# Sandwich kernel (TTT attention + SwiGLU): x loads and output stores reissued as one DMA per chunk, load ranges re-split, FFN weight preparation moved to later steps

A Trainium2 kernel in raw Bass, reviewed for correctness before it was run.

## The reference

~~~python
import numpy as np
import jax
import jax.numpy as jnp
def _softmax(x, axis=-1):
    return jax.nn.softmax(x, axis=axis)
def _gelu(x):
    return jax.nn.gelu(x, approximate=True)
def _silu(x):
    return jax.nn.silu(x)
def _sigmoid(x):
    return jax.nn.sigmoid(x)
def _layernorm(x, axis=-1, eps=1e-05):
    m = jnp.mean(x, axis=axis, keepdims=True)
    v = jnp.var(x, axis=axis, keepdims=True)
    return (x - m) / jnp.sqrt(v + eps)
def _scatter_add(tgt, idx, src, axis=0):
    return tgt.at[idx].add(src)
def _segment_sum(src, seg, n):
    return jax.ops.segment_sum(src, seg, n)
kernel_name = 'mk_sandwich_d1_jaxref_r8_a57384'
def setup_inputs(seed: int=0):
    np.random.seed(seed)
    _w = jnp.asarray
    def _L0_attn_setup():
        import jax, jax.numpy as jnp
        import numpy as np
        B, S, D = (8, 256, 128)
        key = jax.random.key(seed)
        k1, k2, k3, k4 = jax.random.split(key, 4)
        x = jax.random.normal(k1, (B, S, D), dtype=jnp.float32)
        W0 = jax.random.normal(k2, (D, D), dtype=jnp.float32) / jnp.sqrt(jnp.float32(D))
        Wkv = jax.random.normal(k3, (2 * D, D), dtype=jnp.float32) / jnp.sqrt(jnp.float32(D))
        bkv = jax.random.normal(k4, (2 * D,), dtype=jnp.float32) * 0.01
        eta = jnp.float32(0.1)
        return {'x': x, 'W0': W0, 'Wkv': Wkv, 'bkv': bkv, 'eta': eta}
    _L0_attn_in = _L0_attn_setup()
    def _L0_ffn_setup():
        import jax, jax.numpy as jnp
        import numpy as np
        DIM = 128
        HIDDEN = 384
        SCALE = 1.0 / 127.0
        def _dequant(w_int, dtype):
            return w_int.astype(dtype) * jnp.asarray(SCALE, dtype)
        key = jax.random.key(seed)
        k_x, k_g, k_u, k_d = jax.random.split(key, 4)
        x = jax.random.normal(k_x, (4, 256, DIM), dtype=jnp.float32)
        w_gate = jax.random.randint(k_g, (HIDDEN, DIM), -127, 128, dtype=jnp.int32)
        w_up = jax.random.randint(k_u, (HIDDEN, DIM), -127, 128, dtype=jnp.int32)
        w_down = jax.random.randint(k_d, (DIM, HIDDEN), -127, 128, dtype=jnp.int32)
        return {'x': x, 'w_gate': w_gate, 'w_up': w_up, 'w_down': w_down}
    _L0_ffn_in = _L0_ffn_setup()
    _d = {'L0_attn_x': _L0_attn_in['x'], 'L0_attn_W0': _L0_attn_in['W0'], 'L0_attn_Wkv': _L0_attn_in['Wkv'], 'L0_attn_bkv': _L0_attn_in['bkv'], 'L0_attn_eta': _L0_attn_in['eta'], 'L0_ffn_w_gate': _L0_ffn_in['w_gate'], 'L0_ffn_w_up': _L0_ffn_in['w_up'], 'L0_ffn_w_down': _L0_ffn_in['w_down']}
    _x0 = _d['L0_attn_x']
    _d['L0_attn_x'] = jax.random.normal(jax.random.fold_in(jax.random.key(seed), 1), (16, 256, 128), dtype=_x0.dtype)
    del _x0
    return _d
def reference(L0_attn_x, L0_attn_W0, L0_attn_Wkv, L0_attn_bkv, L0_attn_eta, L0_ffn_w_gate, L0_ffn_w_up, L0_ffn_w_down):
    def _L0_attn_ref(x, W0, Wkv, bkv, eta):
        import jax, jax.numpy as jnp
        import numpy as np
        B, S, D = (8, 256, 128)
        b, s, d = x.shape
        v = jnp.einsum('bsd,ed->bse', x, Wkv[d:, :]) + bkv[d:]
        scale = 2.0 / (b * d)
        def step(W, inp):
            xt, vt = inp
            y = xt @ W.T
            err = y - vt
            gW = scale * (err.T @ xt)
            return (W - eta * gW, y)
        xs = jnp.swapaxes(x, 0, 1)
        vs = jnp.swapaxes(v, 0, 1)
        _, ys = jax.lax.scan(step, W0, (xs, vs))
        return jnp.swapaxes(ys, 0, 1)
    def _L0_ffn_ref(x, w_gate, w_up, w_down):
        import jax, jax.numpy as jnp
        import numpy as np
        DIM = 128
        HIDDEN = 384
        SCALE = 1.0 / 127.0
        def _dequant(w_int, dtype):
            return w_int.astype(dtype) * jnp.asarray(SCALE, dtype)
        wg = _dequant(w_gate, x.dtype)
        wu = _dequant(w_up, x.dtype)
        wd = _dequant(w_down, x.dtype)
        gate = jnp.einsum('bsd,hd->bsh', x, wg)
        up = jnp.einsum('bsd,hd->bsh', x, wu)
        h = jax.nn.silu(gate) * up
        return jnp.einsum('bsh,dh->bsd', h, wd)
    x = L0_attn_x
    x = x + _layernorm(_L0_attn_ref(_layernorm(x, axis=-1), L0_attn_W0, L0_attn_Wkv, L0_attn_bkv, L0_attn_eta), axis=-1)
    x = x + _layernorm(_L0_ffn_ref(_layernorm(x, axis=-1), L0_ffn_w_gate, L0_ffn_w_up, L0_ffn_w_down), axis=-1)
    return x
_drawn_inputs = setup_inputs
def setup_inputs(seed=0):
    import zlib
    import numpy as np
    out = dict(_drawn_inputs(seed))
    spreads = {}
    factors = {'L0_attn_bkv': 64.0}
    for name, (base, spread) in spreads.items():
        noise = np.random.default_rng([zlib.crc32(name.encode()), seed]).standard_normal(out[name].shape)
        drawn = base * np.exp(spread * noise) if base else spread * noise
        out[name] = jnp.asarray(drawn.astype(out[name].dtype))
    for name, factor in factors.items():
        out[name] = (out[name] * factor).astype(out[name].dtype)
    return out
~~~

## The kernel before

This version passed the check below.

~~~python
from contextlib import ExitStack
import concourse.bass as bass
from concourse import mybir
F32 = mybir.dt.float32
F32R = mybir.dt.float32r
I32 = mybir.dt.int32
ALU = mybir.AluOpType
ACT = mybir.ActivationFunctionType
AX_X = mybir.AxisListType.X
def ttt_swiglu_kernel(nc, x, w0, wkv, bkv, eta, w_gate, w_up, w_down, out):
    BATCH, SEQ, D = x.shape
    HIDDEN = w_gate.shape[0]
    P = 128
    assert D == P and P % BATCH == 0 and HIDDEN % P == 0
    TS = P // BATCH
    CHUNKS = SEQ // TS
    GC = 2
    GROUPS = CHUNKS // GC
    HT = HIDDEN // P
    RING = 3
    assert TS == 8 and HT == 3 and CHUNKS % GC == 0
    EPS = 1e-5
    QSCALE = 1.0 / 127.0
    INV_SQRT_D = float(D) ** -0.5
    NSQ_COLS = P - 2 * BATCH
    MSQ_AT = 2 * BATCH
    HALF = P // 2
    LOADS = [(0, GC), (GC, 4 * GC), (4 * GC, CHUNKS)]
    with ExitStack() as ctx:
        def sb(name, shape, dt=F32):
            return ctx.enter_context(nc.sbuf_tensor(name, shape, dt))
        def psum(name, shape):
            return ctx.enter_context(nc.psum_tensor(name, shape, F32))
        def sem(name):
            return ctx.enter_context(nc.semaphore(name))
        X = sb("X", [P, CHUNKS, D])
        mean_var = sb("mean_var", [P, RING, GC, 2])
        neg_mean = sb("neg_mean", [P, CHUNKS])
        neg_mean_scaled = sb("neg_mean_scaled", [P, CHUNKS])
        rstd1 = sb("rstd1", [P, CHUNKS])
        shift1 = sb("shift1", [P, CHUNKS])
        raw_stats = sb("raw_stats", [P, RING, GC, 6])
        ident = sb("ident", [P, P])
        center = sb("center", [P, P])
        mask_m = sb("mask_m", [P, GC, P])
        mask_n = sb("mask_n", [P, GC, P])
        eps_col = sb("eps_col", [P, GC])
        neg_half = sb("neg_half", [P, GC])
        table_probe = sb("table_probe", [P, GC])
        eta_col = sb("eta_col", [P, 1])
        neg_c = sb("neg_c", [P, 1])
        w0_rows = sb("w0_rows", [P, D])
        wv_rows = sb("wv_rows", [P, D])
        bias = sb("bias", [P, D])
        bias_mean = sb("bias_mean", [P, 1])
        bias_hi = sb("bias_hi", [P, D], F32R)
        bias_lo = sb("bias_lo", [P, D], F32R)
        bias_parts = sb("bias_parts", [P, D], F32R)
        half_ones = sb("half_ones", [P, P], F32R)
        half_ones_f = sb("half_ones_f", [P, P])
        UT = sb("UT", [P, D])
        WvT = sb("WvT", [P, D])
        gate_i = sb("gate_i", [P, HT, D], I32)
        up_i = sb("up_i", [P, HT, D], I32)
        down_i = sb("down_i", [P, HIDDEN], I32)
        gate_f = sb("gate_f", [P, HT, D])
        up_f = sb("up_f", [P, HT, D])
        down_f = sb("down_f", [P, HIDDEN])
        gateT = sb("gateT", [P, HT, P], F32R)
        upT = sb("upT", [P, HT, P], F32R)
        downT = sb("downT", [P, HT, D])
        xn = [sb(f"xn{k}", [P, GC, D]) for k in range(RING)]
        XT = [sb(f"XT{k}", [P, GC, P]) for k in range(RING)]
        TT = [sb(f"TT{k}", [P, GC, P]) for k in range(RING)]
        M = sb("M", [P, GC, P])
        N = sb("N", [P, GC, P])
        Nsq = sb("Nsq", [P, GC, P])
        Qs = sb("Qs", [P, GC, HALF])
        R = sb("R", [P, D])
        E = sb("E", [P, D])
        y = [sb(f"y{k}", [P, GC, D]) for k in range(RING)]
        xn3 = sb("xn3", [P, GC, D])
        x3hi = sb("x3hi", [P, GC * P], F32R)
        x3lo = sb("x3lo", [P, GC * P], F32R)
        silu = [sb(f"silu{t}", [P, GC * P]) for t in range(HT)]
        h = [sb(f"h{t}", [P, GC, P]) for t in range(HT)]
        squares = {i: sb(f"squares{i}", [P, GC, D]) for i in (2, 3, 4)}
        var1 = [sb(f"var1_{k}", [P, GC]) for k in range(RING)]
        meansq = {i: [sb(f"meansq{i}_{k}", [P, GC]) for k in range(RING)] for i in (2, 3, 4)}
        meansq_eps = {i: [sb(f"meansq_eps{i}_{k}", [P, GC]) for k in range(RING)] for i in (2, 3, 4)}
        rstd = {i: [sb(f"rstd{i}_{k}", [P, GC]) for k in range(RING)] for i in (2, 3, 4)}
        ps_tgn = psum("ps_tgn", [P, 4, P])
        ps_pq = psum("ps_pq", [P, 4, P])
        ps_chain = psum("ps_chain", [P, 4, P])
        ps_y = [psum(f"ps_y{j}", [P, 4, P]) for j in range(GC)]
        ps_gate = psum("ps_gate", [P, 4, P])
        ps_up = psum("ps_up", [P, 4, P])
        ps_down = psum("ps_down", [P, 4, P])
        x_loaded = [sem(f"x_loaded{i}") for i in range(len(LOADS))]
        attn_params_loaded = sem("attn_params_loaded")
        ffn_params_loaded = sem("ffn_params_loaded")
        stored = sem("stored")
        consts = sem("consts")
        scaled = sem("scaled")
        setup_psum = sem("setup_psum")
        u_updated = sem("u_updated")
        wv_ready = sem("wv_ready")
        ffn_psum = sem("ffn_psum")
        ffn_float = sem("ffn_float")
        ffn_ready = sem("ffn_ready")
        raw_done, mean_done = sem("raw_done"), sem("mean_done")
        neg_mean_done = sem("neg_mean_done")
        var1_done, rstd1_done, shift1_done = sem("var1_done"), sem("rstd1_done"), sem("shift1_done")
        xn_done = sem("xn_done")
        xt_psum, xt_done = sem("xt_psum"), sem("xt_done")
        gram_psum, m_done, n_done = sem("gram_psum"), sem("m_done"), sem("n_done")
        nsq_psum, nsq_done = sem("nsq_psum"), sem("nsq_done")
        im_done = sem("im_done")
        p_psum, p_added = sem("p_psum"), sem("p_added")
        q_psum, q_done = sem("q_psum"), sem("q_done")
        qq_psum, t_done = sem("qq_psum"), sem("t_done")
        r_psum, r_done = sem("r_psum"), sem("r_done")
        e_psum, e_done = sem("e_psum"), sem("e_done")
        du_psum = sem("du_psum")
        y_psum, y_done = sem("y_psum"), sem("y_done")
        sq_done = {i: sem(f"sq{i}_done") for i in (2, 3, 4)}
        sq_eps_done = {i: sem(f"sq{i}_eps_done") for i in (2, 3, 4)}
        rstd_done = {i: sem(f"rstd{i}_done") for i in (2, 3, 4)}
        x2_done, xn3_done = sem("x2_done"), sem("xn3_done")
        xn3_psum, x3hi_done, x3lo_done = sem("xn3_psum"), sem("x3hi_done"), sem("x3lo_done")
        gate_psum, up_psum = sem("gate_psum"), sem("up_psum")
        silu_done, h_done = sem("silu_done"), sem("h_done")
        down_psum = sem("down_psum")
        out_done = sem("out_done")
        def has(b, off):
            return not isinstance(b, int) or 0 <= b + off < GROUPS
        def at(b, value):
            return isinstance(b, int) and b == value
        def reached(eng, semaphore, value):
            if not isinstance(value, int) or value > 0:
                eng.wait_ge(semaphore, value)
        def run_steps(eng, step, ahead, behind):
            first_full, last_full = behind, GROUPS - 1 - ahead
            rounds = (last_full - first_full + 1) // RING
            for b in range(-ahead, first_full):
                step(b, b % RING)
            with eng.Fori(0, rounds) as i:
                for s in range(RING):
                    step(i * RING + (first_full + s), (first_full + s) % RING)
            for b in range(first_full + RING * rounds, GROUPS + behind):
                step(b, b % RING)
        x_rows = x.rearrange("b (n t) d -> t b n d", t=TS)
        out_rows = out.rearrange("b (n t) d -> t b n d", t=TS)
        block = ctx.enter_context(nc.Block())
        @block.sync
        def _(sp):
            def load_x(i):
                first, end = LOADS[i]
                for t in range(TS):
                    sp.dma_start(X[BATCH * t:BATCH * (t + 1), first:end, :],
                                 x_rows[t, :, first:end, :]).then_inc(x_loaded[i], 16)
            load_x(0)
            sp.dma_start(eta_col[:], eta.partition_broadcast(P)).then_inc(attn_params_loaded, 16)
            sp.dma_start(w0_rows[:], w0).then_inc(attn_params_loaded, 16)
            sp.dma_start(wv_rows[:], wkv[D:2 * D, :]).then_inc(attn_params_loaded, 16)
            sp.dma_start(bias[:], bkv[0, D:2 * D].partition_broadcast(P)).then_inc(attn_params_loaded, 16)
            load_x(1)
            sp.dma_start(gate_i[:], w_gate.rearrange("(t p) d -> p t d", p=P)).then_inc(ffn_params_loaded, 16)
            sp.dma_start(up_i[:], w_up.rearrange("(t p) d -> p t d", p=P)).then_inc(ffn_params_loaded, 16)
            sp.dma_start(down_i[:], w_down).then_inc(ffn_params_loaded, 16)
            load_x(2)
            with sp.Fori(0, GROUPS) as g:
                sp.wait_ge(out_done, g * GC + GC)
                for t in range(TS):
                    sp.dma_start(out_rows[t, :, bass.ds(g * GC, GC), :],
                                 X[BATCH * t:BATCH * (t + 1), bass.ds(g * GC, GC), :]).then_inc(stored, 16)
            sp.wait_ge(stored, 16 * TS * GROUPS)
        @block.gpsimd
        def _(pool):
            g = nc.gpsimd
            g.memset(ident[:], 0.0).then_inc(consts, 1)
            g.memset(mask_m[:], 1.0).then_inc(consts, 1)
            g.memset(mask_n[:], 1.0).then_inc(consts, 1)
            g.memset(eps_col[:], EPS).then_inc(consts, 1)
            g.memset(neg_half[:], -0.5).then_inc(consts, 1)
            g.memset(Nsq[:, :, NSQ_COLS:P], 0.0).then_inc(consts, 1)
            g.memset(half_ones_f[:], 2.0 / P).then_inc(consts, 1)
            pool.wait_ge(consts, 7)
            g.affine_select(out=ident[:], in_=ident[:], compare_op=ALU.not_equal, fill=1.0, base=0,
                            pattern=[[-1, P]], channel_multiplier=1).then_inc(consts, 1)
            v = mask_m[:].rearrange("p c (j i) -> p c j i", i=BATCH)
            g.affine_select(out=v, in_=v, compare_op=ALU.is_gt, fill=0.0, base=0,
                            pattern=[[0, GC], [BATCH, TS], [0, BATCH]], channel_multiplier=-1).then_inc(consts, 1)
            v = mask_n[:].rearrange("p c (j i) -> p c j i", i=BATCH)
            g.affine_select(out=v, in_=v, compare_op=ALU.is_ge, fill=0.0, base=-BATCH,
                            pattern=[[0, GC], [-BATCH, TS], [0, BATCH]], channel_multiplier=1).then_inc(consts, 1)
            def inverse_root(i, c, k):
                pool.wait_ge(sq_done[i], c * GC + GC)
                g.tensor_tensor(meansq_eps[i][k][:], meansq[i][k][:], eps_col[:], ALU.add).then_inc(sq_eps_done[i], 1)
                pool.wait_ge(sq_eps_done[i], c + 1)
                g.tensor_tensor(rstd[i][k][:], meansq_eps[i][k][:], neg_half[:], ALU.pow).then_inc(rstd_done[i], 1)
            def step(b, k):
                k1, k2 = (k - 1) % RING, (k - 2) % RING
                if has(b, -1):
                    inverse_root(2, b - 1, k1)
                if has(b, 3):
                    a = b + 3
                    cols = bass.ds(a * GC, GC)
                    pool.wait_ge(mean_done, a * GC + GC)
                    g.tensor_tensor(var1[k][:], mean_var[:, k, :, 1], eps_col[:], ALU.add).then_inc(var1_done, 1)
                    pool.wait_ge(var1_done, a + 1)
                    g.tensor_tensor(rstd1[:, cols], var1[k][:], neg_half[:], ALU.pow).then_inc(rstd1_done, 1)
                    pool.wait_ge(rstd1_done, a + 1)
                    pool.wait_ge(neg_mean_done, 2 * a + 2)
                    g.tensor_tensor(shift1[:, cols], neg_mean[:, cols], rstd1[:, cols], ALU.mult).then_inc(shift1_done, 1)
                if has(b, -1):
                    inverse_root(3, b - 1, k1)
                if has(b, 2):
                    a = b + 2
                    ident_both = ident[:].unsqueeze(1).to_broadcast([P, GC, P])
                    pool.wait_ge(m_done, a + 1)
                    g.tensor_tensor(TT[k1][:, :, :], M[:], ident_both, ALU.add).then_inc(im_done, 1)
                if has(b, -2):
                    inverse_root(4, b - 2, k2)
            run_steps(pool, step, 3, 2)
        @block.scalar
        def _(act):
            s = nc.scalar
            def square_sum(i, c, j, k, src, shift=0.0):
                s.activation(squares[i][:, j, :], src, ACT.Square, bias=shift, scale=INV_SQRT_D,
                             accum_out=meansq[i][k][:, j:j + 1]).then_inc(sq_done[i], 1)
            def silu_tile(c, t):
                act.wait_ge(gate_psum, c * HT + (t + 1))
                s.activation(silu[t][:], ps_gate[:, 0:GC, :].rearrange("p c r -> p (c r)"), ACT.Silu,
                             scale=QSCALE).then_inc(silu_done, 1)
            def evict_e(b, j):
                act.wait_ge(e_psum, b * GC + (j + 1))
                s.activation(E[:], ps_y[j][:, 0, :], ACT.Identity).then_inc(e_done, 1)
            def evict_y(b, j, k):
                act.wait_ge(y_psum, b * GC + (j + 1))
                s.activation(y[k][:, j, :], ps_y[j][:, 0, :], ACT.Identity).then_inc(y_done, 1)
            def square_y(b, j, k):
                act.wait_ge(y_done, b * GC + (j + 1))
                square_sum(2, b, j, k, y[k][:, j, :])
            def ffn_weights():
                act.wait_ge(ffn_psum, 1)
                s.activation(gateT[:], ps_gate[:, 0:HT, :], ACT.Identity).then_inc(ffn_ready, 1)
                act.wait_ge(ffn_psum, 2)
                s.activation(upT[:], ps_up[:, 0:HT, :], ACT.Identity).then_inc(ffn_ready, 1)
                act.wait_ge(ffn_psum, 3)
                s.activation(downT[:], ps_down[:, 0:HT, :], ACT.Identity).then_inc(ffn_ready, 1)
            def step(b, k):
                k1, k2 = (k - 1) % RING, (k - 2) % RING
                if has(b, 2):
                    a = b + 2
                    act.wait_ge(shift1_done, a + 1)
                    reached(act, du_psum, b * GC)
                    for j in range(GC):
                        n = a * GC + j
                        s.activation(xn[k1][:, j, :], X[:, n, :], ACT.Identity, bias=shift1[:, bass.ds(n, 1)],
                                     scale=rstd1[:, bass.ds(n, 1)]).then_inc(xn_done, 1)
                if has(b, -2):
                    silu_tile(b - 2, 0)
                if has(b, 0):
                    evict_e(b, 0)
                if has(b, -2):
                    silu_tile(b - 2, 1)
                if has(b, 2):
                    act.wait_ge(xt_psum, b + 3)
                    s.activation(XT[k1][:], ps_tgn[:, 0:GC, :], ACT.Identity).then_inc(xt_done, 1)
                if has(b, 0):
                    evict_y(b, 0, k)
                if has(b, -1):
                    for j in range(GC):
                        n = (b - 1) * GC + j
                        act.wait_ge(x2_done, n + 1)
                        square_sum(3, b - 1, j, k1, X[:, n, :], neg_mean_scaled[:, bass.ds(n, 1)])
                if has(b, -2):
                    silu_tile(b - 2, 2)
                if has(b, 1):
                    act.wait_ge(q_psum, b + 2)
                    s.activation(Qs[:], ps_pq[:, 0:GC, 0:HALF], ACT.Identity).then_inc(q_done, 1)
                if has(b, 0):
                    evict_e(b, 1)
                if has(b, 0):
                    square_y(b, 0, k)
                if has(b, -2):
                    act.wait_ge(down_psum, b - 1)
                    for j in range(GC):
                        square_sum(4, b - 2, j, k2, ps_down[:, j, :])
                if has(b, -1):
                    act.wait_ge(xn3_psum, b)
                    s.activation(x3hi[:], ps_gate[:, 0:GC, :].rearrange("p c r -> p (c r)"),
                                 ACT.Identity).then_inc(x3hi_done, 1)
                if has(b, 0):
                    evict_y(b, 1, k)
                if has(b, 0):
                    square_y(b, 1, k)
                if has(b, 2):
                    act.wait_ge(nsq_psum, b + 3)
                    s.activation(Nsq[:, :, 0:NSQ_COLS], ps_tgn[:, 0:GC, 0:NSQ_COLS],
                                 ACT.Identity).then_inc(nsq_done, 1)
                if at(b, -1):
                    ffn_weights()
            act.wait_ge(consts, 7)
            s.activation(table_probe[:], eps_col[:], ACT.Silu)
            run_steps(act, step, 2, 2)
        @block.vector
        def _(dve):
            v = nc.vector
            def setup():
                dve.wait_ge(attn_params_loaded, 4 * 16)
                v.tensor_tensor(w0_rows[:], w0_rows[:], wv_rows[:], ALU.subtract).then_inc(scaled, 1)
                v.tensor_reduce(bias_mean[:], bias[:], AX_X, ALU.add).then_inc(scaled, 1)
                v.tensor_scalar(neg_c[:], eta_col[:], -2.0 / (BATCH * D), None, ALU.mult).then_inc(scaled, 1)
                dve.wait_ge(consts, 10)
                v.tensor_scalar(center[:], ident[:], 1.0 / D, None, ALU.subtract).then_inc(scaled, 1)
                dve.wait_ge(scaled, 3)
                v.tensor_scalar(mask_m[:], mask_m[:], neg_c[:, 0:1], None, ALU.mult).then_inc(scaled, 1)
                v.tensor_scalar(mask_n[:], mask_n[:], neg_c[:, 0:1], None, ALU.mult).then_inc(scaled, 1)
                v.tensor_scalar(bias_mean[:], bias_mean[:], 1.0 / D, None, ALU.mult).then_inc(scaled, 1)
                dve.wait_ge(scaled, 7)
                v.tensor_scalar(bias[:], bias[:], bias_mean[:, 0:1], None, ALU.subtract).then_inc(scaled, 1)
                v.tensor_copy(half_ones[:], half_ones_f[:]).then_inc(scaled, 1)
                dve.wait_ge(scaled, 8)
                v.tensor_copy(bias_hi[:], bias[:]).then_inc(scaled, 1)
                dve.wait_ge(scaled, 10)
                v.tensor_tensor(bias_lo[:], bias[:], bias_hi[:].bitcast(F32), ALU.subtract).then_inc(scaled, 1)
                v.tensor_copy(bias_parts[0:HALF, :], bias_hi[0:HALF, :].bitcast(F32)).then_inc(scaled, 1)
                dve.wait_ge(scaled, 11)
                v.tensor_copy(bias_parts[HALF:P, :], bias_lo[HALF:P, :].bitcast(F32)).then_inc(scaled, 1)
                dve.wait_ge(setup_psum, 1)
                v.tensor_copy(UT[:], ps_y[0][:, 0, :]).then_inc(u_updated, 1)
                dve.wait_ge(setup_psum, 2)
                v.tensor_copy(WvT[:], ps_y[1][:, 0, :]).then_inc(wv_ready, 1)
            def ffn_weights():
                dve.wait_ge(ffn_params_loaded, 3 * 16)
                v.tensor_copy(gate_f[:], gate_i[:]).then_inc(ffn_float, 1)
                v.tensor_copy(up_f[:], up_i[:]).then_inc(ffn_float, 1)
                v.tensor_copy(down_f[:], down_i[:]).then_inc(ffn_float, 1)
            def evict_r(b, j):
                dve.wait_ge(r_psum, b * GC + (j + 1))
                v.tensor_tensor(R[:], ps_chain[:, 0, :], bias[:], ALU.subtract).then_inc(r_done, 1)
            def update_u(b, j):
                dve.wait_ge(du_psum, b * GC + (j + 1))
                v.scalar_tensor_tensor(out=UT[:], in0=ps_chain[:, 1, :], scalar=neg_c[:, 0:1], in1=UT[:],
                                       op0=ALU.mult, op1=ALU.add).then_inc(u_updated, 1)
            def h_tile(c, t):
                dve.wait_ge(up_psum, c * HT + (t + 1))
                dve.wait_ge(silu_done, c * HT + (t + 1))
                v.scalar_tensor_tensor(out=h[t][:], in0=ps_up[:, 0:GC, :], scalar=QSCALE * QSCALE,
                                       in1=silu[t][:].rearrange("p (c r) -> p c r", c=GC),
                                       op0=ALU.mult, op1=ALU.mult).then_inc(h_done, 1)
            def step(b, k):
                k1, k2 = (k - 1) % RING, (k - 2) % RING
                if has(b, 0):
                    evict_r(b, 0)
                if has(b, -3):
                    c = b - 3
                    dve.wait_ge(rstd_done[4], c + 1)
                    for j in range(GC):
                        n = c * GC + j
                        v.scalar_tensor_tensor(out=X[:, n, :], in0=ps_down[:, j, :], scalar=rstd[4][k][:, j:j + 1],
                                               in1=X[:, n, :], op0=ALU.mult, op1=ALU.add).then_inc(out_done, 1)
                if has(b, 3):
                    a = b + 3
                    for i, (first, _) in enumerate(LOADS):
                        if at(a * GC, first):
                            dve.wait_ge(x_loaded[i], 16 * TS)
                    for j in range(GC):
                        v.bn_stats(raw_stats[:, k, j, :], X[:, a * GC + j, :]).then_inc(raw_done, 1)
                if has(b, -2):
                    h_tile(b - 2, 0)
                if has(b, 1):
                    a = b + 1
                    dve.wait_ge(im_done, a + 1)
                    dve.wait_ge(p_psum, a + 1)
                    if has(b, 3):
                        dve.wait_ge(raw_done, (b + 3) * GC + GC)
                    t_cols = TT[(k + 1) % RING][:, :, MSQ_AT:P]
                    v.tensor_tensor(t_cols, ps_pq[:, 0:GC, MSQ_AT:P], t_cols, ALU.add).then_inc(p_added, 1)
                if has(b, 3):
                    if not has(b, 1):
                        dve.wait_ge(raw_done, (b + 3) * GC + GC)
                    for j in range(GC):
                        v.bn_aggr(mean_var[:, k, j, :], raw_stats[:, k, j, :]).then_inc(mean_done, 1)
                if has(b, -1):
                    c = b - 1
                    dve.wait_ge(rstd_done[2], b)
                    dve.wait_ge(y_done, b * GC)
                    for j in range(GC):
                        n = c * GC + j
                        v.scalar_tensor_tensor(out=X[:, n, :], in0=y[k1][:, j, :], scalar=rstd[2][k1][:, j:j + 1],
                                               in1=X[:, n, :], op0=ALU.mult, op1=ALU.add).then_inc(x2_done, 1)
                if has(b, 3):
                    a = b + 3
                    cols = bass.ds(a * GC, GC)
                    dve.wait_ge(mean_done, a * GC + GC)
                    v.tensor_scalar(neg_mean[:, cols], mean_var[:, k, :, 0], -1.0, None,
                                    ALU.mult).then_inc(neg_mean_done, 1)
                    v.tensor_scalar(neg_mean_scaled[:, cols], mean_var[:, k, :, 0], -INV_SQRT_D, None,
                                    ALU.mult).then_inc(neg_mean_done, 1)
                if at(b, -3):
                    setup()
                if has(b, 0):
                    update_u(b, 0)
                if has(b, -2):
                    h_tile(b - 2, 1)
                if has(b, -2):
                    h_tile(b - 2, 2)
                if has(b, 0):
                    evict_r(b, 1)
                if has(b, -1):
                    c = b - 1
                    dve.wait_ge(rstd_done[3], b)
                    dve.wait_ge(x2_done, b * GC)
                    for j in range(GC):
                        n = c * GC + j
                        v.tensor_scalar(xn3[:, j, :], X[:, n, :], neg_mean[:, bass.ds(n, 1)],
                                        rstd[3][k1][:, j:j + 1], ALU.add, ALU.mult).then_inc(xn3_done, 1)
                if has(b, 2):
                    dve.wait_ge(gram_psum, b + 3)
                    v.tensor_tensor(M[:], ps_tgn[:, 0:GC, :], mask_m[:], ALU.mult).then_inc(m_done, 1)
                    v.tensor_tensor(N[:], ps_tgn[:, 0:GC, :], mask_n[:], ALU.mult).then_inc(n_done, 1)
                if has(b, 1):
                    a = b + 1
                    dve.wait_ge(qq_psum, a + 1)
                    dve.wait_ge(p_added, a + 1)
                    quarter = TT[(k + 1) % RING][0:HALF, :, HALF:P]
                    v.tensor_tensor(quarter, ps_pq[0:HALF, 0:GC, HALF:P], quarter, ALU.add).then_inc(t_done, 1)
                if has(b, 0):
                    update_u(b, 1)
                if has(b, -1):
                    dve.wait_ge(xn3_psum, b)
                    dve.wait_ge(x3hi_done, b)
                    v.tensor_tensor(x3lo[:], ps_gate[:, 0:GC, :].rearrange("p c r -> p (c r)"),
                                    x3hi[:].bitcast(F32), ALU.subtract).then_inc(x3lo_done, 1)
                if at(b, -2):
                    ffn_weights()
            run_steps(dve, step, 3, 3)
        @block.tensor
        def _(pe):
            mm = nc.tensor.matmul
            def setup():
                pe.wait_ge(scaled, 4)
                mm(ps_y[0][:, 0, :], w0_rows[:], center[:], start=True, stop=True).then_inc(setup_psum, 1)
                mm(ps_y[1][:, 0, :], wv_rows[:], center[:], start=True, stop=True).then_inc(setup_psum, 1)
            def ffn_weights():
                for i, (src, dst) in enumerate(((gate_f, ps_gate), (up_f, ps_up))):
                    pe.wait_ge(ffn_float, i + 1)
                    for t in range(HT):
                        last = nc.tensor.transpose(dst[:, t, :], src[:, t, :], ident[:])
                    last.then_inc(ffn_psum, 1)
                pe.wait_ge(ffn_float, 3)
                for t in range(HT):
                    last = mm(ps_down[:, t, :], down_f[:, t * P:(t + 1) * P], center[:], start=True, stop=True)
                last.then_inc(ffn_psum, 1)
            def chain_r(b, j, k):
                n = b * GC + j
                pe.wait_ge(u_updated, n + 1)
                pe.wait_ge(xt_done, b + 1)
                mm(ps_chain[:, 0, :], XT[k][:, j, :], UT[:], start=True, stop=True).then_inc(r_psum, 1)
            def chain_e(b, j, k):
                n = b * GC + j
                pe.wait_ge(r_done, n + 1)
                pe.wait_ge(t_done, b + 1)
                if at(n, 0):
                    pe.wait_ge(wv_ready, 1)
                reached(pe, y_done, n - 1)
                mm(ps_y[j][:, 0, :], TT[k][:, j, :], R[:], start=True, stop=False,
                   skip_group_check=True).then_inc(e_psum, 1)
            def chain_u(b, j, k):
                n = b * GC + j
                pe.wait_ge(e_done, n + 1)
                mm(ps_chain[:, 1, :], xn[k][:, j, :], E[:], start=True, stop=True).then_inc(du_psum, 1)
                mm(ps_y[j][:, 0, :], XT[k][:, j, :], WvT[:], start=False, stop=False, skip_group_check=True)
                if at(n, 0):
                    pe.wait_ge(scaled, 13)
                mm(ps_y[j][:, 0, :], half_ones[:], bias_parts[:], start=False, stop=True,
                   skip_group_check=True).then_inc(y_psum, 1)
            def gate_up(c, t):
                if t == 0:
                    pe.wait_ge(x3hi_done, c + 1)
                    pe.wait_ge(x3lo_done, c + 1)
                    if at(c, 0):
                        pe.wait_ge(ffn_ready, 3)
                reached(pe, silu_done, c * HT + t)
                flat = ps_gate[:, 0:GC, :].rearrange("p c r -> p (c r)")
                mm(flat, gateT[:, t, :], x3hi[:], start=True, stop=False)
                mm(flat, gateT[:, t, :], x3lo[:], start=False, stop=True).then_inc(gate_psum, 1)
                reached(pe, h_done, c * HT + t)
                flat = ps_up[:, 0:GC, :].rearrange("p c r -> p (c r)")
                mm(flat, upT[:, t, :], x3hi[:], start=True, stop=False)
                mm(flat, upT[:, t, :], x3lo[:], start=False, stop=True).then_inc(up_psum, 1)
            def down(c, j):
                if j == 0:
                    reached(pe, out_done, c * GC)
                for t in range(HT):
                    pe.wait_ge(h_done, c * HT + (t + 1))
                    last = mm(ps_down[:, j, :], h[t][:, j, :], downT[:, t, :], start=(t == 0), stop=(t == HT - 1))
                if j == GC - 1:
                    last.then_inc(down_psum, 1)
            def step(b, k):
                k1, kn = (k - 1) % RING, (k + 1) % RING
                if has(b, 0):
                    chain_r(b, 0, k)
                if has(b, -2):
                    gate_up(b - 2, 0)
                if has(b, 1):
                    pe.wait_ge(nsq_done, b + 2)
                    pe.wait_ge(im_done, b + 2)
                    reached(pe, t_done, b + 1)
                    for j in range(GC):
                        last = mm(ps_pq[:, j, MSQ_AT:P], Nsq[:, j, :], TT[kn][:, j, MSQ_AT:P], start=True, stop=True)
                    last.then_inc(p_psum, 1)
                if has(b, 0):
                    chain_e(b, 0, k)
                if has(b, -2):
                    gate_up(b - 2, 1)
                if has(b, 2):
                    a = b + 2
                    pe.wait_ge(xn_done, a * GC + GC)
                    reached(pe, nsq_done, b + 2)
                    if at(b, -2):
                        pe.wait_ge(consts, 10)
                    for j in range(GC):
                        last = nc.tensor.transpose(ps_tgn[:, j, :], xn[k1][:, j, :], ident[:])
                    last.then_inc(xt_psum, 1)
                if has(b, 0):
                    chain_u(b, 0, k)
                if has(b, -2):
                    gate_up(b - 2, 2)
                if has(b, 1):
                    pe.wait_ge(p_added, b + 2)
                    for j in range(GC):
                        last = mm(ps_pq[:, j, 0:HALF], Nsq[:, j, :], TT[kn][:, j, HALF:P], start=True, stop=True)
                    last.then_inc(q_psum, 1)
                if has(b, 0):
                    chain_r(b, 1, k)
                if has(b, -2):
                    down(b - 2, 0)
                if has(b, 2):
                    pe.wait_ge(xt_done, b + 3)
                    for j in range(GC):
                        last = mm(ps_tgn[:, j, :], XT[k1][:, j, :], XT[k1][:, j, :], start=True, stop=True)
                    last.then_inc(gram_psum, 1)
                if has(b, 0):
                    chain_e(b, 1, k)
                if has(b, -2):
                    down(b - 2, 1)
                if has(b, 1):
                    pe.wait_ge(q_done, b + 2)
                    for j in range(GC):
                        last = mm(ps_pq[0:HALF, j, HALF:P], Nsq[:, j, 0:HALF], Qs[:, j, :], start=True, stop=True)
                    last.then_inc(qq_psum, 1)
                if has(b, -1):
                    pe.wait_ge(xn3_done, b * GC)
                    reached(pe, silu_done, (b - 1) * HT)
                    if at(b, 1):
                        pe.wait_ge(ffn_ready, 1)
                    for j in range(GC):
                        last = nc.tensor.transpose(ps_gate[:, j, :], xn3[:, j, :], ident[:])
                    last.then_inc(xn3_psum, 1)
                if has(b, 0):
                    chain_u(b, 1, k)
                if has(b, 2):
                    pe.wait_ge(m_done, b + 3)
                    pe.wait_ge(n_done, b + 3)
                    for j in range(GC):
                        last = mm(ps_tgn[:, j, 0:NSQ_COLS], M[:, j, :], N[:, j, 0:NSQ_COLS], start=True, stop=True)
                    last.then_inc(nsq_psum, 1)
                if at(b, -2):
                    ffn_weights()
            setup()
            run_steps(pe, step, 2, 2)
_NAMES = ["L0_attn_x", "L0_attn_W0", "L0_attn_Wkv", "L0_attn_bkv", "L0_attn_eta",
          "L0_ffn_w_gate", "L0_ffn_w_up", "L0_ffn_w_down"]
def kernel(**inputs):
    import numpy as np
    import concourse.bacc as bacc
    from concourse.bass_utils import run_bass_kernel_spmd
    nc = bacc.Bacc("TRN2", target_bir_lowering=False, num_devices=1)
    arrays, args = {}, []
    for name in _NAMES:
        a = np.ascontiguousarray(inputs[name])
        if a.ndim < 2:
            a = a.reshape(1, -1)
        arrays[name + "_dram"] = a
        args.append(nc.dram_tensor(name + "_dram", a.shape, mybir.dt.from_np(a.dtype), kind="ExternalInput").ap())
    shape = inputs["L0_attn_x"].shape
    out = nc.dram_tensor("out_dram", shape, F32, kind="ExternalOutput").ap()
    ttt_swiglu_kernel(nc, *args, out)
    result = run_bass_kernel_spmd(nc, [arrays], core_ids=[0])
    return result.results[0]["out_dram"]
~~~

## The change

The input and output transfers become one 128-partition DMA per chunk, replacing eight DMAs of 16 partitions each. The load ranges are split more finely so that the second group's statistics can start as soon as its own chunks have landed. Each output chunk is stored once its own `out_done` increment arrives, without waiting for its group. The FFN weight conversion, transposes and evictions move one or two pipeline steps later, so that they do not delay the start of the recurrent chain.

~~~diff
--- before.py
+++ after.py
@@ -24,9 +24,9 @@
     INV_SQRT_D = float(D) ** -0.5
     NSQ_COLS = P - 2 * BATCH
     MSQ_AT = 2 * BATCH
     HALF = P // 2
-    LOADS = [(0, GC), (GC, 4 * GC), (4 * GC, CHUNKS)]
+    LOADS = [(0, GC), (GC, 2 * GC), (2 * GC, 4 * GC), (4 * GC, CHUNKS)]
     with ExitStack() as ctx:
         def sb(name, shape, dt=F32):
             return ctx.enter_context(nc.sbuf_tensor(name, shape, dt))
         def psum(name, shape):
@@ -154,12 +154,10 @@
         block = ctx.enter_context(nc.Block())
         @block.sync
         def _(sp):
             def load_x(i):
-                first, end = LOADS[i]
-                for t in range(TS):
-                    sp.dma_start(X[BATCH * t:BATCH * (t + 1), first:end, :],
-                                 x_rows[t, :, first:end, :]).then_inc(x_loaded[i], 16)
+                for n in range(*LOADS[i]):
+                    sp.dma_start(X[:, n, :], x_rows[:, :, n, :]).then_inc(x_loaded[i], 16)
             load_x(0)
             sp.dma_start(eta_col[:], eta.partition_broadcast(P)).then_inc(attn_params_loaded, 16)
             sp.dma_start(w0_rows[:], w0).then_inc(attn_params_loaded, 16)
             sp.dma_start(wv_rows[:], wkv[D:2 * D, :]).then_inc(attn_params_loaded, 16)
@@ -168,14 +166,12 @@
             sp.dma_start(gate_i[:], w_gate.rearrange("(t p) d -> p t d", p=P)).then_inc(ffn_params_loaded, 16)
             sp.dma_start(up_i[:], w_up.rearrange("(t p) d -> p t d", p=P)).then_inc(ffn_params_loaded, 16)
             sp.dma_start(down_i[:], w_down).then_inc(ffn_params_loaded, 16)
             load_x(2)
-            with sp.Fori(0, GROUPS) as g:
-                sp.wait_ge(out_done, g * GC + GC)
-                for t in range(TS):
-                    sp.dma_start(out_rows[t, :, bass.ds(g * GC, GC), :],
-                                 X[BATCH * t:BATCH * (t + 1), bass.ds(g * GC, GC), :]).then_inc(stored, 16)
-            sp.wait_ge(stored, 16 * TS * GROUPS)
+            with sp.Fori(0, CHUNKS) as n:
+                sp.wait_ge(out_done, n + 1)
+                sp.dma_start(out_rows[:, :, n, :], X[:, n, :]).then_inc(stored, 16)
+            sp.wait_ge(stored, 16 * CHUNKS)
         @block.gpsimd
         def _(pool):
             g = nc.gpsimd
             g.memset(ident[:], 0.0).then_inc(consts, 1)
@@ -299,9 +295,9 @@
                 if has(b, 2):
                     act.wait_ge(nsq_psum, b + 3)
                     s.activation(Nsq[:, :, 0:NSQ_COLS], ps_tgn[:, 0:GC, 0:NSQ_COLS],
                                  ACT.Identity).then_inc(nsq_done, 1)
-                if at(b, -1):
+                if at(b, 0):
                     ffn_weights()
             act.wait_ge(consts, 7)
             s.activation(table_probe[:], eps_col[:], ACT.Silu)
             run_steps(act, step, 2, 2)
@@ -365,9 +361,9 @@
                 if has(b, 3):
                     a = b + 3
                     for i, (first, _) in enumerate(LOADS):
                         if at(a * GC, first):
-                            dve.wait_ge(x_loaded[i], 16 * TS)
+                            dve.wait_ge(x_loaded[i], 16 * (LOADS[i][1] - first))
                     for j in range(GC):
                         v.bn_stats(raw_stats[:, k, j, :], X[:, a * GC + j, :]).then_inc(raw_done, 1)
                 if has(b, -2):
                     h_tile(b - 2, 0)
@@ -434,9 +430,9 @@
                     dve.wait_ge(xn3_psum, b)
                     dve.wait_ge(x3hi_done, b)
                     v.tensor_tensor(x3lo[:], ps_gate[:, 0:GC, :].rearrange("p c r -> p (c r)"),
                                     x3hi[:].bitcast(F32), ALU.subtract).then_inc(x3lo_done, 1)
-                if at(b, -2):
+                if at(b, -1):
                     ffn_weights()
             run_steps(dve, step, 3, 3)
         @block.tensor
         def _(pe):
@@ -568,9 +564,9 @@
                     pe.wait_ge(n_done, b + 3)
                     for j in range(GC):
                         last = mm(ps_tgn[:, j, 0:NSQ_COLS], M[:, j, :], N[:, j, 0:NSQ_COLS], start=True, stop=True)
                     last.then_inc(nsq_psum, 1)
-                if at(b, -2):
+                if at(b, 0):
                     ffn_weights()
             setup()
             run_steps(pe, step, 2, 2)
 _NAMES = ["L0_attn_x", "L0_attn_W0", "L0_attn_Wkv", "L0_attn_bkv", "L0_attn_eta",
~~~

## The check

The check is the build for the chip, then a run in the instruction-level simulator with its race detector on. The run must end, and the outputs must be finite and agree with the reference within bounds. The ways it can end:

A. it passes
B. a data race: two accesses to the same memory (SBUF, PSUM or DRAM) that nothing orders, a PSUM bank conflict among them
C. a semaphore race: a wait that different increments can meet, or an increment or clear that is not ordered with a wait and can change what the wait sees
D. deadlock or hang: instructions wait on each other for ever, whether the build finds the cycle, the simulator stops, or the run times out
E. NaN or inf turns up in an output or on the way
F. wrong values: finite, but they differ from the reference by more than the check allows
G. a read of memory that was never written or still holds another tile's data, or an access out of bounds
H. the build refuses the kernel: no space, an operand or instruction that the hardware rules do not allow, or a check of the builder such as low-precision accumulation
I. the chip stops the program with an error

## The review, before the run

**Sizes.** BATCH=16, TS=8, CHUNKS=32, GC=2, GROUPS=16, RING=3. The new `LOADS` is [(0,2), (2,4), (4,8), (8,32)], and `x_loaded` is sized by `len(LOADS)`, so there are four semaphores.

**Load counts against waits (least trusted place).** The sync block calls `load_x(0)`, then `load_x(1)` after the bias load, then `load_x(2)` after the FFN weights. The line numbers of the two sync hunks leave exactly two unchanged lines between them, the bias DMA and `load_x(1)`. Nothing follows `load_x(2)` but the store loop, so `load_x(3)` is never issued.
- Range 0: 2 DMAs give 32, and the wait is 16*2=32.
- Range 1: 2 DMAs give 32, and the wait is 32.
- Range 2: 4 DMAs give 64, and the wait is 64.
- Range 3: 0 DMAs give 0, and the wait is 16*24=384.

The vector engine does reach the last wait. `run_steps(dve, step, 3, 3)` unrolls b=-3..2 with integer b. At b=1, a=4 and `at(a * GC, first)` compares 8 with 8, so `dve.wait_ge(x_loaded[i], 16 * (LOADS[i][1] - first))` is emitted for i=3. The old three-entry list ended at index 2, which matched the three calls. The new list does not.

**What the others do then.** DVE stops at b=1 after `evict_r(1, 0)`.
- PE stops at `pe.wait_ge(p_added, b + 2)`, needing 3 where DVE has given 2.
- ScalarE stops on `x2_done` >= 1, which DVE would raise later in the same step.
- GpSimd stops on `mean_done` >= 10 with 8 given.
- SP stops on `out_done` >= 1, because the first `out_done` comes from DVE at b=3.

No engine can raise `x_loaded[3]`. The wait also guards `bn_stats` on chunk 8, so the unwritten chunks 8..31 are never read and no NaN or unwritten read comes first.

**Load and store layout.** `x_rows[:, :, n, :]` is [8, 16, 128] with t outermost. `X[:, n, :]` is [128, 128] with partition 16t+b, so the element order agrees. The shapes differ in rank, so a builder that demanded identical shapes would refuse it. The passing `eta_col` load probably already pairs different ranks through `partition_broadcast`. Some build risk remains.

**Runtime index.** `out_rows[:, :, n, :]` indexes with the loop value. `X[:, n, :]` with a runtime n is already used in the ScalarE and VectorE loops.

**Stores.** `out_done` rises once per chunk in chunk order from one engine, and the wait is n+1. The final wait is 16*32=512, and 32 DMAs give 512. The store reads X after the last write to that chunk. Safe.

**FFN preparation move.** DVE converts at the end of b=-1, PE transposes at the end of b=0, and ScalarE evicts at the end of b=0.
- PE there waits only on `ffn_float`, which the earlier DVE step supplies. ScalarE waits on `ffn_psum` 1..3, which PE supplies. There is no cycle.
- `ps_gate` is next written by the xn3 transpose at b=1, behind `pe.wait_ge(ffn_ready, 1)`.
- `ps_up` and `ps_down` are next written at b=2, behind `pe.wait_ge(ffn_ready, 3)`.
- No other user touches these three banks before that. No bank conflict.

**Semaphore sharing.** Several DMAs share one `x_loaded[i]`, but each wait asks for the full total, so partial increments cannot satisfy it.

**Numerics.** No arithmetic changed.

Chances: A 2%, B 1%, C 1%, D 89%, E 0.5%, F 0.5%, G 1%, H 4.5%, I 0.5%.

Forecast: D.

## The result

The version deadlocked.

~~~text
DeadlockException: Deadlock detected!
simulate(): machine quiescent with 29 timeline(s) still parked — deadlock:
  core 0 I-143: parked on SemWait { wait: SyncWait { sync_type: semaphore, id: 116, ant_name: Some("mean_done"), wait_mode: sem_ge_imm, wait_value: Some(10), wait_reg: None }, receive_overhead_ns: 35 }
  core 0 I-145: parked on DeviceAcquire { device: Engine { engine: Pool, component: WAIT_STAGE }, role: OTHER, parts: DeviceParts { mask: 65535, mode: 0 } }
  core 0 I-147: parked on DeviceAcquire { device: Engine { engine: Pool, component: WAIT_STAGE }, role: OTHER, parts: DeviceParts { mask: 65535, mode: 0 } }
  core 0 I-1731: parked on DeviceAcquire { device: Engine { engine: PE, component: WAIT_STAGE }, role: OTHER, parts: DeviceParts { mask: 65535, mode: 0 } }
  core 0 I-1731: parked on SemWait { wait: SyncWait { sync_type: semaphore, id: 131, ant_name: Some("p_added"), wait_mode: sem_ge_imm, wait_value: Some(3), wait_reg: None }, receive_overhead_ns: 29 }
  core 0 I-1732: parked on DeviceAcquire { device: Engine { engine: PE, component: WAIT_STAGE }, role: OTHER, parts: DeviceParts { mask: 65535, mode: 0 } }
  core 0 I-1734: parked on DeviceAcquire { device: Engine { engine: PE, component: WAIT_STAGE }, role: OTHER, parts: DeviceParts { mask: 65535, mode: 0 } }
  core 0 I-2302: parked on SemWait { wait: SyncWait { sync_type: semaphore, id: 162, ant_name: Some("out_done"), wait_mode: sem_ge_reg, wait_value: None, wait_reg: Some("SP_tmp_72") }, receive_overhead_ns: 0 }
  core 0 I-449: parked on DeviceAcquire { device: Engine { engine: Activation, component: WAIT_STAGE }, role: OTHER, parts: DeviceParts { mask: 65535, mode: 0 } }
  core 0 I-449: parked on SemWait { wait: SyncWait { sync_type: semaphore, id: 152, ant_name: Some("x2_done"), wait_mode: sem_ge_imm, wait_value: Some(1), wait_reg: None }, receive_overhead_ns: 8 }
  core 0 I-451: parked on DeviceAcquire { device: Engine { engine: Activation, component: WAIT_STAGE }, role: OTHER, parts: DeviceParts { mask: 65535, mode: 0 } }
  core 0 I-453: parked on DeviceAcquire { device: Engine { engine: Activation, component: WAIT_STAGE }, role: OTHER, parts: DeviceParts { mask: 65535, mode: 0 } }
  core 0 I-455: parked on DeviceAcquire { device: Engine { engine: Activation, component: WAIT_STAGE }, role: OTHER, parts: DeviceParts { mask: 65535, mode: 0 } }
  core 0 I-457: parked on DeviceAcquire { device: Engine { engine: Activation, component: WAIT_STAGE }, role: OTHER, parts: DeviceParts { mask: 65535, mode: 0 } }
[cut]
~~~

## The repair

A later version passed the same check. Against the failing version:

~~~diff
--- before.py
+++ after.py
@@ -166,7 +166,8 @@
             sp.dma_start(gate_i[:], w_gate.rearrange("(t p) d -> p t d", p=P)).then_inc(ffn_params_loaded, 16)
             sp.dma_start(up_i[:], w_up.rearrange("(t p) d -> p t d", p=P)).then_inc(ffn_params_loaded, 16)
             sp.dma_start(down_i[:], w_down).then_inc(ffn_params_loaded, 16)
-            load_x(2)
+            for i in range(2, len(LOADS)):
+                load_x(i)
             with sp.Fori(0, CHUNKS) as n:
                 sp.wait_ge(out_done, n + 1)
                 sp.dma_start(out_rows[:, :, n, :], X[:, n, :]).then_inc(stored, 16)
~~~

## Why

**The fault.** The change grew `LOADS` from three ranges to four: `LOADS = [(0, GC), (GC, 2 * GC), (2 * GC, 4 * GC), (4 * GC, CHUNKS)]`. `x_loaded` has one semaphore per range, because it is built over `range(len(LOADS))`. The vector engine's wait is also driven by the list, through `for i, (first, _) in enumerate(LOADS)`.

The sync block is not driven by the list. It still issues three hand-written calls, and the last is `load_x(2)`. Index 2 used to mean chunks 8 to 31 and now means chunks 4 to 7. No DMA is issued for chunks 8 to 31, so `x_loaded[3]` stays at 0.

**The waiter, in code order.** With GC = 2 the fourth range starts at chunk 8. In the vector step b = 1, a = b + 3 = 4 and a * GC = 8, so `dve.wait_ge(x_loaded[i], 16 * (LOADS[i][1] - first))` is emitted with i = 3 and value 16 * 24 = 384. Before it in that step stands only `evict_r(1, 0)`. After it stand the increments of `p_added`, `mean_done` and `x2_done`.

The instruction that should raise the semaphore belongs in the sync block, between `load_x(2)` and the store loop. It does not exist. This is a wait with no producer, and the other engines queue up behind it.

**The tool's numbers.**
- GpSimd waits on `mean_done` >= 10. Vector steps -3 to 0 give four groups of 2, which is 8. At b = 1 GpSimd asks for a * GC + GC = 10.
- TensorE waits on `p_added` >= 3. Vector steps -1 and 0 give 2. At b = 1 TensorE asks for b + 2 = 3.
- ScalarE waits on `x2_done` >= 1. At b = 1 it asks for n + 1 with n = 0, and the first increment stands later in vector step 1.
- SP waits on `out_done` through a register. The first `out_done` is in vector step b = 3, which is never reached.

All four need an instruction that stands behind the parked wait in the vector program. Nothing can move, and the simulator reports "machine quiescent with 29 timeline(s) still parked".

**The repair.** `for i in range(2, len(LOADS)):` with `load_x(i)` issues ranges 2 and 3. Range 3 is 24 DMAs of 16 each, so `x_loaded[3]` reaches exactly 384. This cures the fault: the missing data is now loaded, and the wait keeps its meaning as the guard before `bn_stats` reads chunk 8.

The repair touches nothing else. The one-DMA-per-chunk loads, the per-chunk stores and the moved `ffn_weights()` calls are all in the version that passed, so they have nothing to do with the deadlock.

**Not settled.** The printed list is cut, and the vector engine's own parked wait is not in the part shown. That it stands on `x_loaded[3]` comes from the code and from the agreement of the four printed waits, and the one-place repair confirms it. Whether the new transfers are faster is not shown.

## On a chip

Yes, a chip would hang too: the DMAs that should raise `x_loaded[3]` are not in the program, so the vector engine's wait can never be met. This rests on the code, and on the Trainium skill's page "Debugging Trainium Hangs", which names unsatisfiable semaphore waits as a cause of kernel hangs. No chip run is shown.

## The review in hindsight

The review was right in both letter and cause. The deciding step was to list DMAs against waits range by range, ending in "Range 3: 0 DMAs give 0, and the wait is 16*24=384." To be sure that no call was hidden between the printed hunks, it used the hunk line numbers and found only the bias DMA and `load_x(1)` there.

It then checked that the wait is really emitted, by finding the step (b = 1, a = 4) in which `at(a * GC, first)` holds for i = 3. It also predicted where the others would stop: `p_added` at 3, `mean_done` at 10, `x2_done` at 1 and `out_done` in the store loop. The tool's message shows these same waits; the value for `out_done` sits in a register and is not printed.

It also explained why a read of unwritten memory would not come first: the same wait stands before `bn_stats` on chunk 8. The small build risk it left open for operands of different rank is closed by the repaired version, which keeps those lines and passes. No real flaw shows.

## What to carry to other kernels

When a change lengthens a table, find every place that uses it, and separate the places that loop over it from those that name indices by hand. Here the semaphores and the waits followed the new length of `LOADS`, while the calls that issue the loads did not. For each semaphore, write the increments that are actually issued beside the value waited for; a row with zero increments and a wait above zero that the program reaches is a hang. The waits that a deadlock report prints may all be downstream, so look for the engine whose later increments they all need.
